# A change to a kernel

A Trainium2 kernel in raw Bass. Each change is traced through the code before it is run; then its result is given, and at the end why.

## The inputs

The reference program's inputs, by name, type and shape:

~~~text
L0_attn_x: float32 [1, 2048, 128]
L0_attn_Wq: float32 [128, 128]
L0_attn_Wk: float32 [128, 128]
L0_attn_Wv: float32 [128, 128]
L0_attn_Wqkv: float32 [384, 128]
L0_attn_bqkv: float32 [384]
L0_attn_Wop: float32 [32, 128]
L0_attn_W2: float32 [1, 32]
L0_attn_b2: float32 [1]
L0_ffn_Wqkv: float32 [6, 128, 3072]
L0_ffn_q_scale: float32 [6, 64]
L0_ffn_k_scale: float32 [6, 64]
L0_ffn_Wo: float32 [6, 1024, 128]
L0_ffn_ln_g: float32 [6, 128]
L0_ffn_ln_b: float32 [6, 128]
L0_ffn_W1: float32 [6, 128, 682]
L0_ffn_b1: float32 [6, 682]
L0_ffn_W2: float32 [6, 341, 128]
L0_ffn_b2: float32 [6, 128]
~~~

## The kernel

This version passes the check below. Parts that the changes do not touch are left out, as marked.

~~~python
from contextlib import ExitStack
import concourse.bass as bass
from concourse import mybir
F32 = mybir.dt.float32
I32 = mybir.dt.int32
BF16 = mybir.dt.bfloat16
ALU = mybir.AluOpType
ACT = mybir.ActivationFunctionType
AX = mybir.AxisListType.X
P = 128
L = 2048
D = 128
HALF = D // 2
TILES = L // P
DEPTH = 6
HEADS = 16
DH = 64
PAIRS = HEADS // 2
INNER = HEADS * DH
WIN = 32
WINS = P // WIN
SLOTS = 2 * WIN
HID = int(D * 4 * 2 / 3)
HCH = (HID + P - 1) // P
CHUNK = [min(P, HID - c * P) for c in range(HCH)]
UNITS = DEPTH * TILES
DUOS = UNITS // 2
W2T = 2 * P
PAD = WIN
EPS = 1e-5
QK_SCALE = 8.0
NEG = -1e30
MAGIC = float(0x5F3759DF - (1 << 22) - (1 << 31))
LP, LS, LG = 0, 1, 2
LYA, LYB, LC, LW1, LW2 = 4, 5, 6, 7, 8
STEPS = UNITS - 2 + LW2 + 1
GH = 4
GD = D // GH
LEARNED = 32
WINDOWS = (32.0, 64.0, 128.0, 256.0)
BIG = 1e18
class Step:
    def __init__(self, s, block):
        self.s, self.block = s, block
    def on(self, lag):
        return 0 <= self.s - lag < UNITS
    def par(self, lag):
        return (self.s - lag) % 2
    def tile(self, lag):
        return (self.s - lag) % TILES
    def layer(self, lag):
        return (self.s - lag) // TILES
    def count(self, lag, back=0):
        u = min(self.s - lag - back, UNITS - 1)
        return self.block * UNITS + max(u + 1, 0)
    def duo_on(self, lag):
        return (self.s - lag) % 2 == 0 and 0 <= (self.s - lag) // 2 < DUOS
    def duo(self, lag):
        return (self.s - lag) // 2
    def duo_col(self, lag):
        return PAD + self.duo(lag) % (TILES // 2) * W2T
    def duo_layer(self, lag):
        return self.duo(lag) // (TILES // 2)
    def duos(self, lag, back=0):
        return self.block * DUOS + max(self.duo(lag) - back + 1, 0)
    def roots(self):
        full = self.block * (UNITS + 3)
        return full + (self.s + 1 if self.s < UNITS else UNITS + (self.s - UNITS) // 2 + 1)
def wait(eng, sem, value):
    if value > 0:
        eng.wait_ge(sem, value)
def steps(block, body):
    for s in range(STEPS):
        body(Step(s, block))
def build(nc, x, fWqkv, fqs, fks, fWo, fg, fb, fW1, fb1, fW2, fb2,
          aWqT, aWqkvT, abqkT, abv, aWopT, aW2T, ab2,
          c_rope, c_decay, c_mask, c_ident, c_dist, out):
    vo_scr = nc.dram_tensor("vo_scr", (DEPTH, P, HEADS * D), F32, kind="Internal").ap()
    w1_scr = nc.dram_tensor("w1_scr", (DEPTH, P, 2 * HID), F32, kind="Internal").ap()
    ctx = ExitStack()
    with ctx:
        def sb(name, shape, dt=F32):
            return ctx.enter_context(nc.sbuf_tensor(name, shape, dt))
        def sem(name):
            return ctx.enter_context(nc.semaphore(name))
        x_res = sb("x_res", [P, TILES, D])
        stream = sb("stream", [P, PAD + L + 2])
# ... lines 88 to 90 left out
        ident = sb("ident", [P, P])
# ... lines 92 to 107 left out
        ARENA = 29000
        arena = sb("arena", [P, ARENA])
        used = [0]
        def carve(n):
            a = arena[:, used[0]:used[0] + n]
            used[0] += n
            assert used[0] <= ARENA, used[0]
            return a
        k_bd = [carve(PAIRS * 2 * (WIN + P)).rearrange("p (c e t) -> p c e t", c=PAIRS, e=2) for _ in range(2)]
        zeroed = used[0]
        x_win = [carve(WINS * D).rearrange("p (w d) -> p w d", w=WINS) for _ in range(2)]
        table = [carve(4 * DH) for _ in range(2)]
        stage0 = used[0]
        raw = [carve(INNER) for _ in range(2)]
# ... lines 122 to 124 left out
        q_t = carve(INNER)
        prob = carve(HEADS * SLOTS)
        prob_t = carve(INNER)
        g_t = [carve(HEADS * W2T).rearrange("p (h j t) -> p h j t", h=HEADS, j=2) for _ in range(2)]
# ... lines 129 to 145 left out
        f_wvt = [carve(INNER) for _ in range(2)]
# ... lines 147 to 179 left out
        def ln_out(n):
            return g_mask if n == 1 else ln_scratch
        A = ctx.enter_context(nc.psum_tensor("ps_a", [P, 1024], F32))
        T = [ctx.enter_context(nc.psum_tensor(f"ps_t{n}", [P, 512], F32)) for n in range(2)]
        S = ctx.enter_context(nc.psum_tensor("ps_s", [P, 1024], F32))
        H = [ctx.enter_context(nc.psum_tensor(f"ps_h{n}", [P, 512], F32)) for n in range(2)]
        def s_bank(k):
            return (A, S)[k // 2 % 2][:, k % 2 * 512:k % 2 * 512 + 512]
        def post_banks(g):
            return (T[0], T[1]) if g % 2 == 0 else (A[:, 0:512], A[:, 512:1024])
# ... lines 190 to 194 left out
        fold_in0, fold_in1, wvt_ps, wvt_sb, vo_ps, vo_act, vo_dve, bias_ps, w1g_done, fold_out0, fold_out1 = map(
            sem, "fold_in0 fold_in1 wvt_ps wvt_sb vo_ps vo_act vo_dve bias_ps w1g_done fold_out0 fold_out1".split())
        fold_in, fold_out = (fold_in0, fold_in1), (fold_out0, fold_out1)
# ... lines 198 to 201 left out
        (qt_ps, qt_sb, kt_ps, kt_sb, halo, scores_ps, max_done, sub_done, exp_done, sum_done, rsum_done, prob_done) = map(
            sem, ("qt_ps qt_sb kt_ps kt_sb halo scores_ps max_done sub_done exp_done sum_done rsum_done "
                  "prob_done").split())
        (xw_ps, xw_sb, pt_ps, pt_sb, mean_ps, mean_act, mean_dve) = map(
            sem, "xw_ps xw_sb pt_ps pt_sb mean_ps mean_act mean_dve".split())
        (y1_ps, res1, cen_ps, var_done, xn_done, xnt_ps, xnt_sb, h_ps, gelu_done, hid_done, y2_ps, res2) = map(
            sem, "y1_ps res1 cen_ps var_done xn_done xnt_ps xnt_sb h_ps gelu_done hid_done y2_ps res2".split())
        g_qin, g_qin_sb, g_relu_sb, g_qk_ps, g_q_sb, g_k_sb = map(
# ... lines 210 to 215 left out
        CONST_DMAS = 7 + 6 + 6
        G_DMAS = 8
        FOLD_DMAS = 3
        def weights_in(block, layer):
            first = 4 if block == 0 else 20 + 8
            return 16 * (first + 4 * max(layer - 1, 0))
        block = ctx.enter_context(nc.Block())
# ... lines 223 to 227 left out
            def load_fold(layer):
                par = layer % 2
                for dst, src in ((f_wv[par], fWqkv[layer][:, 2 * INNER:3 * INNER]),
                                 (f_wo[par].rearrange("p (c n) -> p c n", c=PAIRS),
                                  fWo[layer].rearrange("(c p) n -> p c n", p=P)),
                                 (f_w1[par], fW1[layer])):
                    sp.dma_start(dst, src).then_inc(fold_in[par], 16)
            def load_qk(layer):
                sp.dma_start(w_qk[:, layer % 2, :], fWqkv[layer][:, 0:2 * INNER]).then_inc(w_in, 16)
                sp.dma_start(w_2[:, layer % 2, :].rearrange("p (c n) -> p c n", c=HCH), fW2[layer]).then_inc(w_in, 16)
            def load_folded(layer):
                sp.dma_start(w_vo[:, layer % 2].rearrange("p h n -> p (h n)"), vo_scr[layer]).then_inc(w_in, 16)
                sp.dma_start(w_1[:, layer % 2, :], w1_scr[layer]).then_inc(w_in, 16)
# ... lines 241 to 274 left out
            def stack(blk):
                for layer in range(2, DEPTH):
                    sp.wait_ge(y2_ps, blk * DUOS + (layer - 1) * TILES // 2)
                    load_qk(layer)
                    load_folded(layer)
# ... lines 280 to 296 left out
        def _(pool):
            pool.memset(half_pow[:], -0.5).then_inc(misc_done, 1)
            def layer_norm_rstd(n):
                pool.wait_ge(ln_mv, n + 1)
                pool.tensor_scalar(rstd[:], mv[:, :, 1], EPS, None, ALU.add).then_inc(ln_rstd, 1)
                pool.wait_ge(ln_rstd, 2 * n + 1)
                pool.tensor_tensor(rstd[:], rstd[:], half_pow[:], ALU.pow).then_inc(ln_rstd, 1)
            def make_table(st, lag):
                wait(pool, t1_k, st.count(lag, 2))
                wait(pool, sw_k, st.count(lag, 2))
                pool.tensor_tensor(table[st.par(lag)], rope[:, st.tile(lag), :], qk_gain[:, st.layer(lag), :],
                                   ALU.mult).then_inc(table_ready, 1)
            def body(st):
                def swap_halves(n, raw_s, sw_s, used_s, used):
                    tab = table[st.par(LP)].rearrange("p (a h d) -> p a h d", a=4, h=2)[:, 2 * n + 1]
                    src = raw[n].rearrange("p (c h d) -> p c h d", h=2, d=DH // 2)
                    dst = swapped.rearrange("p (c h d) -> p c h d", h=2, d=DH // 2)
                    wait(pool, used_s, used)
                    pool.wait_ge(table_ready, st.count(LP))
                    pool.wait_ge(raw_s, st.count(LP))
                    for h in range(2):
                        last = pool.tensor_tensor(dst[:, :, h, :], src[:, :, 1 - h, :],
                                                  tab[:, h:h + 1, :].to_broadcast([P, HEADS, DH // 2]), ALU.mult)
                    last.then_inc(sw_s, 1)
                def add_swapped(n, sw_s, t1_s, add_s):
                    r = rot[n][st.par(LP)]
                    pool.wait_ge(sw_s, st.count(LP))
                    pool.wait_ge(t1_s, st.count(LP))
                    pool.tensor_tensor(r, r, swapped, ALU.add).then_inc(add_s, 1)
                def normalise(n, add_s, rot_s):
                    r = rot[n][st.par(LP)].rearrange("p (h d) -> p h d", d=DH)
                    pool.wait_ge(add_s, st.count(LP))
                    pool.wait_ge(root_done, st.roots())
                    pool.tensor_tensor(r, r, rn[st.par(LP)][:, n * HEADS:(n + 1) * HEADS].unsqueeze(2)
                                       .to_broadcast([P, HEADS, DH]), ALU.mult).then_inc(rot_s, 1)
# ... lines 332 to 346 left out
            def zero_blocks():
                pool.memset(arena[:, 0:zeroed], 0.0).then_inc(zero_done, 1)
# ... lines 349 to 364 left out
        def _(dve):
# ... lines 366 to 380 left out
            def post(n):
                for g in range(4):
                    dve.wait_ge(post_ps, 4 * n + g + 1)
                    for h, bank in enumerate(post_banks(g)):
                        dst = x_res[:, 4 * g:4 * g + 4, h * HALF:(h + 1) * HALF]
                        last = dve.scalar_tensor_tensor(dst, bank[:, 0:4 * HALF].rearrange("p (t d) -> p t d", t=4),
                                                        0.5, dst, ALU.mult, ALU.add)
                    last.then_inc(post_add, 1)
                dve.wait_ge(post_add, 4 * n + 4)
            root_steps = [0]
            def roots(st):
                a, b = (0 if st.on(LP) else 2 * HEADS), (2 * HEADS + 2 if st.duo_on(LC) else 2 * HEADS)
                half, t, r = (S[:, n * 64 + a:n * 64 + b] for n in range(3))
                y, u, dst = ny[:, a:b], nu[:, a:b], rn[st.s % 2][:, a:b]
                def chained(op):
                    op.then_inc(root_step, 1)
                    root_steps[0] += 1
                    dve.wait_ge(root_step, root_steps[0])
                if st.on(LP):
                    dve.wait_ge(red_q, st.count(LP))
                    dve.wait_ge(red_k, st.count(LP))
                    wait(dve, rot_k, st.count(LP, 2))
                    chained(dve.tensor_scalar(S[:, 0:2 * HEADS], ss[:, 0:2 * HEADS], 1e-24, 0.5, ALU.max, ALU.mult))
                if st.duo_on(LC):
                    dve.wait_ge(var_done, st.duos(LC))
                    chained(dve.tensor_scalar(S[:, 2 * HEADS:b], ss[:, 2 * HEADS:b], EPS, 0.5, ALU.add, ALU.mult))
                chained(dve.tensor_scalar(y.bitcast(I32), half.bitcast(I32), -0.5, MAGIC, ALU.mult, ALU.add))
                chained(dve.tensor_tensor(t, half, y, ALU.mult))
                chained(dve.tensor_tensor(t, t, y, ALU.mult))
                chained(dve.scalar_tensor_tensor(y, t, 1.5, y, ALU.subtract, ALU.mult))
                chained(dve.tensor_tensor(t, half, y, ALU.mult))
                chained(dve.tensor_tensor(r, t, y, ALU.mult))
                chained(dve.tensor_scalar(u, r, 1.5, -2.5, ALU.mult, ALU.add))
                chained(dve.tensor_tensor(t, r, u, ALU.mult))
                dve.scalar_tensor_tensor(dst, t, 1.875, y, ALU.add, ALU.mult).then_inc(root_done, 1)
            def body(st):
                s3 = S[:].rearrange("p (h k) -> p h k", k=SLOTS)
                def first_part(n, raw_s, turned, t1_s):
                    tab = table[st.par(LP)][:, 2 * n * DH:(2 * n + 1) * DH]
                    dve.wait_ge(raw_s, st.count(LP))
                    dve.wait_ge(table_ready, st.count(LP))
                    wait(dve, turned, 2 * st.count(LP, 2))
                    dve.tensor_tensor(rot[n][st.par(LP)].rearrange("p (h d) -> p h d", d=DH),
                                      A[:].rearrange("p (h d) -> p h d", d=DH),
                                      tab.unsqueeze(1).to_broadcast([P, HEADS, DH]), ALU.mult).then_inc(t1_s, 1)
                def sums(n, sq_s, red_s):
                    dve.wait_ge(sq_s, st.count(LP))
                    dve.tensor_reduce(ss[:, n * HEADS:(n + 1) * HEADS], square.rearrange("p (h d) -> p h d", d=DH),
                                      AX, ALU.add).then_inc(red_s, 1)
                def hidden(c):
                    k = CHUNK[c]
                    dve.wait_ge(gelu_done, HCH * st.duos(LW1, 1) + c + 1)
                    wait(dve, y2_ps, st.duos(LW1, 1))
                    dve.scalar_tensor_tensor(hid[0:k, c, :], H[0][0:k, 0:W2T], b1[0:k, st.duo_layer(LW1), c, 0:1],
                                             gelu[0:k, c, :], ALU.add, ALU.mult).then_inc(hid_done, 1)
                if st.duo_on(LC):
                    c0 = st.duo_col(LC)
                    dve.wait_ge(y1_ps, st.duos(LC))
                    lo, hi = stream[0:HALF, c0:c0 + W2T], stream[HALF:P, c0 + 1:c0 + 1 + W2T]
                    dve.tensor_tensor(lo, H[1][0:HALF, 0:W2T], lo, ALU.add)
                    dve.tensor_tensor(hi, H[1][HALF:P, 0:W2T], hi, ALU.add).then_inc(res1, 1)
                if st.on(LG):
                    dve.wait_ge(exp_done, st.count(LG))
                    dve.tensor_reduce(ssum, s3, AX, ALU.add).then_inc(sum_done, 1)
                    dve.wait_ge(sum_done, st.count(LG))
                    dve.reciprocal(rsum, ssum).then_inc(rsum_done, 1)
                    dve.wait_ge(rsum_done, st.count(LG))
                    wait(dve, pt_ps, 2 * st.count(LG, 1))
                    dve.tensor_tensor(prob.rearrange("p (h k) -> p h k", k=SLOTS), s3,
                                      rsum.unsqueeze(2).to_broadcast([P, HEADS, SLOTS]), ALU.mult)\
                       .then_inc(prob_done, 1)
                if st.on(LP):
                    first_part(0, raw_q, qt_ps, t1_q)
                    sums(0, sq_q, red_q)
                    first_part(1, raw_k, kt_ps, t1_k)
                if st.duo_on(LW2):
                    c0, b = st.duo_col(LW2), st.duo_layer(LW2)
                    dve.wait_ge(y2_ps, st.duos(LW2))
                    lo, hi = stream[0:HALF, c0:c0 + W2T], stream[HALF:P, c0 + 1:c0 + 1 + W2T]
                    dve.scalar_tensor_tensor(lo, H[0][0:HALF, W2T:2 * W2T], b2_col[0:HALF, b:b + 1], lo,
# ... lines 461 to 465 left out
                if st.on(LP) or st.duo_on(LC):
                    if st.on(LG):
                        dve.wait_ge(prob_done, st.count(LG))
                    roots(st)
                if st.duo_on(LC):
                    dve.wait_ge(root_done, st.roots())
                    wait(dve, xnt_ps, st.duos(LC, 1))
                    for j in range(2):
                        last = dve.tensor_scalar(xn[:, j * P:(j + 1) * P], H[0][:, j * P:(j + 1) * P],
                                                 rn[st.s % 2][:, 2 * HEADS + j:2 * HEADS + j + 1], None, ALU.mult)
                    last.then_inc(xn_done, 1)
                if st.on(LG):
                    u = st.s - LG
                    dve.wait_ge(mean_ps, 2 * st.count(LG))
                    dve.tensor_copy(g_t[u // 2 % 2][:, :, u % 2, HALF:P], A[:].rearrange("p (h t) -> p h t", t=HALF))\
                       .then_inc(mean_dve, 1)
                if st.duo_on(LW1):
                    hidden(0)
# ... lines 484 to 492 left out
            def start(n, blk):
                layer_norm(n)
                for g in range(4):
                    dve.wait_ge(ln_ps, 4 * n + g + 1)
                    c0 = PAD + g * 512
                    dve.tensor_copy(stream[0:HALF, c0:c0 + 512], T[g % 2][0:HALF, :])
                    dve.tensor_copy(stream[HALF:P, c0 + 1:c0 + 513], T[g % 2][HALF:P, :]).then_inc(ln_lo, 1)
                dve.memset(stream[:, 0:PAD], 0.0)
                dve.memset(stream[HALF:P, PAD:PAD + 1], 0.0).then_inc(stream_in, 1)
            def fold(layer):
                par = layer % 2
                dve.wait_ge(fold_in[par], 16 * FOLD_DMAS * (layer // 2 + 1))
                if layer >= 4:
                    dve.wait_ge(fold_out[par], 16 * 2 * (layer // 2))
                dst = w_1[:, layer, :] if layer < 2 else f_w1g[par]
                dve.tensor_scalar(dst, f_w1[par], ln_g[:, layer:layer + 1], None, ALU.mult).then_inc(w1g_done, 1)
                here = w_vo[:, layer] if layer < 2 else f_vo[par]
                here = here.rearrange("p (e c) n -> p e c n", e=2)[:, :, PAIRS // 2:PAIRS, :]
                dve.wait_ge(vo_ps, 2 * layer + 2)
                dve.tensor_copy(here, S[:].rearrange("p (e c n) -> p e c n", e=2, n=D)).then_inc(vo_dve, 1)
            dve.wait_ge(x_in, 64)
            dve.wait_ge(const_in, 16 * CONST_DMAS)
            dve.tensor_copy(mask[:], mask_in.rearrange("p (t k) -> p t k", t=2))
            dve.tensor_scalar(center[:], ident[:], -1.0 / D, None, ALU.add)
            dve.tensor_copy(ident_b[:], ident[:]).then_inc(cast_done, 1)
            start(0, 0)
            for layer in range(DEPTH):
                fold(layer)
            dve.wait_ge(bias_ps, DEPTH)
            hb = H[0][:, 0:DEPTH * HCH * 2].rearrange("p (l c e) -> p l c e", l=DEPTH, c=HCH)
            dve.tensor_tensor(b1[:, :, 0:2, :], hb[:, :, 0:2, :], b1_in[:, :, 0:2, :], ALU.add)
# ... lines 524 to 555 left out
            def mask_row(t, h):
                keys = L - t * P
                dve.tensor_scalar(g_mask[:, 0:keys], g_dist[:, 0:keys], g_thr[:, t, h:h + 1], -BIG,
                                  ALU.is_gt, ALU.mult).then_inc(g_msk, 1)
# ... lines 560 to 578 left out
            def evacuate(n, part):
                for gidx, w in tgroups[n][2 * part:2 * part + 2]:
                    if gidx % 2 == 1:
                        wait(dve, g_ops, n - 1)
                        dve.wait_ge(g_tps, gidx + 1)
                        c = gidx - tgroups[n][0][0]
                        dve.tensor_copy(g_pt[n % 2][:, c * 512:c * 512 + w], T[gidx % 2][:, 0:w]).then_inc(g_pt_dve, 1)
            def update(t):
                dve.wait_ge(g_ops2, t + 1)
                dve.wait_ge(g_exp, GH * (t + 1))
                b = t % 2
                dve.reciprocal(g_rs[:, GH * b:GH * b + GH], g_sum[:, GH * b:GH * b + GH]).then_inc(g_rsd, 1)
                dve.wait_ge(g_rsd, t + 1)
                for h in range(GH):
                    c = slice(h * GD, (h + 1) * GD)
                    last = dve.scalar_tensor_tensor(x_res[:, t, c], H[1][:, h * GD:(h + 1) * GD],
                                                    g_rs[:, GH * b + h:GH * b + h + 1], x_res[:, t, c],
                                                    ALU.mult, ALU.add)
                last.then_inc(g_upd, 1)
            UN = TILES * GH
# ... lines 599 to 614 left out
        def _(act):
            def body(st):
                def hidden(c):
                    k = CHUNK[c]
                    act.wait_ge(h_ps, HCH * st.duos(LW1, 1) + c + 1)
                    wait(act, hid_done, HCH * st.duos(LW1, 1))
                    act.activation(gelu[0:k, c, :], H[0][0:k, W2T:2 * W2T], ACT.Gelu,
                                   bias=b1[0:k, st.duo_layer(LW1), c, 1:2]).then_inc(gelu_done, 1)
                if st.on(LG):
                    act.wait_ge(sub_done, st.count(LG))
                    act.activation(S[:], S[:], ACT.Exp).then_inc(exp_done, 1)
                if st.on(LP):
                    act.wait_ge(proj_q, st.count(LP))
                    wait(act, sw_q, st.count(LP, 1))
                    wait(act, sq_q, st.count(LP, 1))
                    act.activation(raw[0], A[:], ACT.Copy).then_inc(raw_q, 1)
                if st.on(LS):
                    wait(act, scores_ps, st.count(LS, 1))
                    for n in range(2):
                        act.wait_ge(qt_ps, 2 * st.count(LS) - 1 + n)
                        act.activation(q_t[:, n * 512:(n + 1) * 512], T[n][:], ACT.Copy).then_inc(qt_sb, 1)
                if st.on(LP):
                    wait(act, red_k, st.count(LP, 1))
                    act.wait_ge(raw_q, st.count(LP))
                    act.activation(square, raw[0], ACT.Square).then_inc(sq_q, 1)
                if st.duo_on(LC):
                    act.wait_ge(cen_ps, st.duos(LC))
                    wait(act, root_done, st.roots() - 1)
                    for j in range(2):
                        last = act.activation(junk[:, j * P:(j + 1) * P], H[0][:, j * P:(j + 1) * P], ACT.Square, scale=float(D) ** -0.5,
                                              accum_out=ss[:, 2 * HEADS + j:2 * HEADS + j + 1])
                    last.then_inc(var_done, 1)
                if st.on(LG):
                    wait(act, mean_ps, 2 * st.count(LG, 1))
                    for n in range(2):
                        act.wait_ge(pt_ps, 2 * st.count(LG) - 1 + n)
                        act.activation(prob_t[:, n * 512:(n + 1) * 512], T[n][:], ACT.Copy).then_inc(pt_sb, 1)
                if st.duo_on(LW1):
                    act.wait_ge(xnt_ps, st.duos(LW1))
                    wait(act, h_ps, HCH * st.duos(LW1, 1))
                    act.activation(xn_t, H[0][:, 0:W2T], ACT.Copy).then_inc(xnt_sb, 1)
                if st.on(LP):
                    act.wait_ge(proj_k, st.count(LP))
                    wait(act, sw_k, st.count(LP, 1))
                    wait(act, sq_k, st.count(LP, 1))
                    act.activation(raw[1], A[:], ACT.Copy).then_inc(raw_k, 1)
                    act.wait_ge(red_q, st.count(LP))
                    act.wait_ge(raw_k, st.count(LP))
                    act.activation(square, raw[1], ACT.Square).then_inc(sq_k, 1)
                if st.on(LS):
                    act.wait_ge(zero_done, st.block + 1)
                    wait(act, scores_ps, st.count(LS, 2))
                    wait(act, halo, st.count(LS, 2))
                    for n in range(2):
                        act.wait_ge(kt_ps, 2 * st.count(LS) - 1 + n)
                        for e in range(2):
                            r = slice(e * DH, (e + 1) * DH)
                            last = act.activation(k_bd[st.par(LS)][r, 4 * n:4 * n + 4, e, WIN:WIN + P],
                                                  T[n][r, :].rearrange("p (c t) -> p c t", c=4), ACT.Copy)
                        last.then_inc(kt_sb, 1)
                if st.on(LG):
                    u = st.s - LG
                    wait(act, y1_ps, st.block * DUOS + u // 2 - 1)
                    if u == 0 and st.block == 0:
                        for n in range(2):
                            act.wait_ge(fold_out[n], 16 * DEPTH)
                    act.wait_ge(mean_ps, 2 * st.count(LG) - 1)
                    act.activation(g_t[u // 2 % 2][:, :, u % 2, 0:HALF], A[:].rearrange("p (h t) -> p h t", t=HALF),
                                   ACT.Copy).then_inc(mean_act, 1)
                if st.duo_on(LW1):
                    hidden(0)
                if st.on(LP):
                    act.wait_ge(xw_ps, st.count(LP))
                    wait(act, mean_ps, 2 * st.count(LP, 2))
                    act.activation(x_win[st.par(LP)].rearrange("p w d -> p (w d)"), T[0][:], ACT.Copy)\
                       .then_inc(xw_sb, 1)
                if st.duo_on(LW1):
                    hidden(1)
                    hidden(2)
            def fold(layer):
                par = layer % 2
                wait(act, vo_ps, 2 * (layer - 1))
                for n in range(2):
                    act.wait_ge(wvt_ps, 2 * layer + n + 1)
                    act.activation(f_wvt[par][:, n * 512:(n + 1) * 512], T[n][:], ACT.Copy).then_inc(wvt_sb, 1)
                if layer >= 4:
                    act.wait_ge(fold_out[par], 16 * 2 * (layer // 2))
                here = w_vo[:, layer] if layer < 2 else f_vo[par]
                here = here.rearrange("p (e c) n -> p e c n", e=2)[:, :, 0:PAIRS // 2, :]
                act.wait_ge(vo_ps, 2 * layer + 1)
                act.activation(here, A[:].rearrange("p (e c n) -> p e c n", e=2, n=D), ACT.Copy).then_inc(vo_act, 1)
            for layer in range(DEPTH):
                fold(layer)
            act.wait_ge(misc_done, 2)
            steps(0, body)
            for g in range(4):
                act.wait_ge(ln_ps, 4 + g + 1)
                act.activation(g_xt[:, g * 512:(g + 1) * 512], T[g % 2][:], ACT.Copy).then_inc(ln_lo, 1)
            for g in range(4):
                bank = A[:, (g % 2) * 512:(g % 2) * 512 + 512]
                act.wait_ge(g_qin, g + 1)
                act.activation(g_in[:, g * 512:(g + 1) * 512], bank, ACT.Copy).then_inc(g_qin_sb, 1)
                act.activation(g_relu[:, g * 512:(g + 1) * 512], bank, ACT.Relu).then_inc(g_relu_sb, 1)
            act.wait_ge(g_zero, 1)
# ... lines 719 to 732 left out
            UN = TILES * GH
            def evacuate(n, part):
                for gidx, w in tgroups[n][2 * part:2 * part + 2]:
                    if gidx % 2 == 0:
                        wait(act, g_ops, n - 1)
                        act.wait_ge(g_tps, gidx + 1)
                        c = gidx - tgroups[n][0][0]
                        act.activation(g_pt[n % 2][:, c * 512:c * 512 + w], T[0][:, 0:w], ACT.Copy)\
                           .then_inc(g_pt_act, 1)
# ... lines 742 to 761 left out
        def _(pe):
            def ln_transposes(n):
                if n == 0:
                    pe.wait_ge(const_in, 16 * CONST_DMAS)
                for g in range(4):
                    if g >= 2 or n:
                        wait(pe, ln_lo, 4 * n + g - 1)
                    pe.wait_ge(ln_norm, 4 * n + g + 1)
                    for k in range(4):
                        t = 4 * g + k
                        last = pe.transpose(T[g % 2][:, k * P:(k + 1) * P], ln_out(n)[:, t * D:(t + 1) * D], ident[:])
                    last.then_inc(ln_ps, 1)
            def post(n):
                wait(pe, res2, (n + 1) * DUOS)
                for g in range(4):
                    if g >= 2 or n:
                        wait(pe, post_add, 4 * n + g - 1)
                    for k in range(4):
                        c0 = PAD + (4 * g + k) * P
                        lo, hi = post_banks(g)
                        pe.transpose(lo[:, k * HALF:(k + 1) * HALF], stream[0:HALF, c0:c0 + P], ident[0:HALF, 0:HALF])
                        last = pe.transpose(hi[:, k * HALF:(k + 1) * HALF], stream[HALF:P, c0 + 1:c0 + P + 1],
                                            ident[HALF:P, HALF:P])
                    last.then_inc(post_ps, 1)
            def fold(layer):
# ... lines 787 to 800 left out
                for half, bank in enumerate((A, S)):
                    pe.wait_ge(wvt_sb, 2 * layer + half + 1)
                    wait(pe, (vo_act, vo_dve)[half], layer)
                    for c in range(4 * half, 4 * half + 4):
                        for e in range(2):
# ... lines 806 to 810 left out
            def body(st):
                def transposes(src, s):
                    for n in range(2):
                        for c in range(4 * n, 4 * n + 4):
                            last = pe.transpose(T[n][:, c % 4 * P:(c % 4 + 1) * P], src[:, c * P:(c + 1) * P], ident[:])
                        last.then_inc(s, 1)
                def project(part, sem_out):
                    c0 = PAD + st.tile(LP) * P
                    for n in range(2):
                        off = part * INNER + n * 512
                        last = pe.matmul(A[:, n * 512:(n + 1) * 512], stream[:, c0:c0 + P],
                                         w_qk[:, st.layer(LP) % 2, off:off + 512], start=True, stop=True)
                    last.then_inc(sem_out, 1)
                def means(half):
                    u = st.s - LG
                    for w in (2 * half, 2 * half + 1):
                        for e in range(2):
                            r = slice(e * DH, (e + 1) * DH)
                            dst = A[:, e * 512:(e + 1) * 512].rearrange("p (c t) -> p c t", c=PAIRS)
                            src = prob_t.rearrange("p (c t) -> p c t", c=PAIRS)
                            last = pe.matmul(dst[:, :, w % 2 * WIN:(w % 2 + 1) * WIN], x_win[u % 2][r, w, :],
                                             src[r, :, w * WIN:(w + 1) * WIN], start=True, stop=True)
                    last.then_inc(mean_ps, 1)
                def mixed(lag, heads):
                    d = st.duo(lag)
                    for h in heads:
                        last = pe.matmul(H[1][:, 0:W2T], w_vo[:, st.duo_layer(lag) % 2, h, :],
                                         g_t[d % 2][:, h].rearrange("p j t -> p (j t)"),
                                         start=(h == 0), stop=(h == HEADS - 1))
                    if heads[-1] == HEADS - 1:
                        last.then_inc(y1_ps, 1)
                def hidden(c):
                    k = CHUNK[c]
                    for e in range(2):
                        off = e * HID + c * P
                        last = pe.matmul(H[0][0:k, e * W2T:(e + 1) * W2T], w_1[:, st.duo_layer(LW1) % 2, off:off + k],
                                         xn_t, start=True, stop=True)
                    last.then_inc(h_ps, 1)
                if st.on(LP):
                    if st.tile(LP) == 0:
                        pe.wait_ge(w_in, weights_in(st.block, st.layer(LP)))
                    if st.layer(LP) > 0:
                        pe.wait_ge(res2, st.block * DUOS + (st.s - TILES) // 2 + 1)
                    wait(pe, t1_k, st.count(LP, 1))
                    wait(pe, mean_dve, st.count(LG, 1))
                    project(0, proj_q)
                if st.on(LS):
                    pe.wait_ge(rot_q, st.count(LS))
                    pe.wait_ge(xw_sb, st.count(LS))
                    wait(pe, kt_sb, 2 * st.count(LS, 1))
                    transposes(rot[0][st.par(LS)], qt_ps)
                if st.duo_on(LC):
                    pe.wait_ge(res1, st.duos(LC))
                    wait(pe, hid_done, HCH * st.duos(LC, 1))
                    for j in range(2):
                        c0 = st.duo_col(LC) + j * P
# ... lines 867 to 869 left out
                if st.duo_on(LW1):
                    pe.wait_ge(xn_done, st.duos(LW1))
                    for j in range(2):
                        last = pe.transpose(H[0][:, j * P:(j + 1) * P], xn[:, j * P:(j + 1) * P], ident[:])
                    last.then_inc(xnt_ps, 1)
                if st.duo_on(LYA):
                    pe.wait_ge(mean_act, st.block * UNITS + 2 * st.duo(LYA) + 2)
                    pe.wait_ge(mean_dve, st.block * UNITS + 2 * st.duo(LYA) + 2)
                    wait(pe, res1, st.duos(LYA, 1))
                    mixed(LYA, range(0, 4))
                if st.duo_on(LYB):
                    mixed(LYB, range(8, 12))
                if st.on(LG):
                    pe.wait_ge(prob_done, st.count(LG))
                    pe.wait_ge(qt_sb, 2 * st.count(LS))
                    pe.wait_ge(kt_sb, 2 * st.count(LS, 1))
                    transposes(prob, pt_ps)
                if st.on(LP):
                    pe.wait_ge(t1_q, st.count(LP))
                    project(1, proj_k)
                if st.on(LS):
                    pe.wait_ge(rot_k, st.count(LS))
                    pe.wait_ge(qt_sb, 2 * st.count(LS))
                    wait(pe, pt_sb, 2 * st.count(LG))
                    transposes(rot[1][st.par(LS)], kt_ps)
                if st.duo_on(LW2):
                    pe.wait_ge(hid_done, HCH * st.duos(LW2))
                    if st.duo_on(LC):
                        pe.wait_ge(var_done, st.duos(LC))
                    for c in range(HCH):
                        last = pe.matmul(H[0][:, W2T:2 * W2T], w_2[0:CHUNK[c], st.duo_layer(LW2) % 2, c * D:(c + 1) * D],
                                         hid[0:CHUNK[c], c, :], start=(c == 0), stop=(c == HCH - 1))
                    last.then_inc(y2_ps, 1)
                if st.duo_on(LW1):
                    pe.wait_ge(xnt_sb, st.duos(LW1))
                    hidden(0)
                if st.on(LG):
                    for n in range(2):
                        pe.wait_ge(pt_sb, 2 * st.count(LG) - 1 + n)
                    pe.wait_ge(xw_sb, st.count(LG))
                    wait(pe, t1_k, st.count(LP))
                    wait(pe, mean_dve, st.count(LG, 1))
                    means(0)
                if st.duo_on(LYA):
                    mixed(LYA, range(4, 6))
                if st.duo_on(LYB):
                    mixed(LYB, range(12, 14))
                if st.on(LG):
                    pe.wait_ge(mean_act, st.count(LG))
                    means(1)
                if st.on(LP):
                    if st.on(LS):
                        pe.wait_ge(kt_sb, 2 * st.count(LS))
                    for w in range(WINS):
                        c0 = PAD + st.tile(LP) * P + (w - 1) * WIN
                        for e in range(2):
                            last = pe.matmul(T[0][e * SLOTS:(e + 1) * SLOTS, w * D:(w + 1) * D],
                                             stream[:, c0:c0 + SLOTS], ident[:], start=True, stop=True)
                    last.then_inc(xw_ps, 1)
                if st.duo_on(LW1):
                    pe.wait_ge(hid_done, HCH * st.duos(LW1, 1) + 1)
                    hidden(1)
                if st.on(LS):
                    wait(pe, prob_done, st.count(LS, 1))
                    wait(pe, root_done, st.roots())
                    for n in range(2):
                        pe.matmul(S[:, n * 512:(n + 1) * 512], ident_b[:],
                                  mask[:, min(st.tile(LS), 1):min(st.tile(LS), 1) + 1, :].to_broadcast([P, 8, SLOTS]),
                                  start=True, stop=True)
                    wait(pe, halo, st.count(LS, 1))
                    for n in range(2):
                        pe.wait_ge(kt_sb, 2 * st.count(LS) - 1 + n)
                        for c in range(4 * n, 4 * n + 4):
                            for w in range(WINS):
                                last = pe.matmul(S[w * WIN:(w + 1) * WIN, c * P:(c + 1) * P],
                                                 q_t[:, c * P + w * WIN:c * P + (w + 1) * WIN],
                                                 k_bd[st.par(LS)][:, c, :, w * WIN:w * WIN + SLOTS],
                                                 start=False, stop=True, skip_group_check=True)
                    last.then_inc(scores_ps, 1)
                if st.duo_on(LYA):
                    mixed(LYA, range(6, 8))
                if st.duo_on(LYB):
                    mixed(LYB, range(14, 16))
                if st.duo_on(LW1):
                    pe.wait_ge(hid_done, HCH * st.duos(LW1, 1) + 2)
                    hidden(2)
            ln_transposes(0)
            pe.wait_ge(cast_done, 1)
            pe.wait_ge(ln_lo, 4)
            for layer in range(DEPTH):
                fold(layer)
            pe.wait_ge(vo_act, DEPTH)
            pe.wait_ge(vo_dve, DEPTH)
            pe.wait_ge(misc_done, 2)
            pe.wait_ge(w1g_done, DEPTH)
            pe.wait_ge(stream_in, 1)
            steps(0, body)
# ... lines 967 to 1002 left out
            UN = TILES * GH
            done = [0]
            def transpose_groups(m, part):
                first = tgroups[m][0][0]
                for gidx, w in tgroups[m][2 * part:2 * part + 2]:
                    if gidx >= 2:
                        pe.wait_ge(g_pt_act if gidx % 2 == 0 else g_pt_dve, gidx // 2)
                    c = gidx - first
                    for k in range(w // P):
                        last = pe.transpose(T[gidx % 2][:, k * P:(k + 1) * P],
                                            g_s[m % 2][:, c * 512 + k * P:c * 512 + (k + 1) * P], ident[:])
                    last.then_inc(g_tps, 1)
# ... lines 1015 to 1058 left out
def constants():
    import numpy as np
    half = np.arange(0, DH, 2, dtype=np.float32)
# ... lines 1062 to 1071 left out
    decay = np.tile(base ** (P // (WIN // 2)), 4).astype(np.float32)[:, None]
# ... lines 1073 to 1080 left out
def kernel(**inputs):
# ... lines 1082 to 1098 left out
    args = {k: nc.dram_tensor(k, v.shape, mybir.dt.from_np(v.dtype), kind="ExternalInput").ap()
            for k, v in arrays.items()}
    out = nc.dram_tensor("out", (1, L, D), F32, kind="ExternalOutput").ap()
# ... lines 1102 to 1105 left out
~~~

## The check

Each version is built for the chip and then run in the instruction-level simulator with its race detector on. The run must end, and the outputs must be finite and agree with the reference within bounds. A version can fail by a data race, a semaphore race, a deadlock, NaN or inf, wrong values, a read of memory that it has not written, or a refusal by the build. The simulator fills memory that was never written with NaN and refuses most reads of bytes that still belong to an earlier tile.

## Change 1, to the kernel above

~~~diff
--- before.py
+++ after.py
@@ -115,7 +115,7 @@
             return a
         k_bd = [carve(PAIRS * 2 * (WIN + P)).rearrange("p (c e t) -> p c e t", c=PAIRS, e=2) for _ in range(2)]
         zeroed = used[0]
-        x_win = [carve(WINS * D).rearrange("p (w d) -> p w d", w=WINS) for _ in range(2)]
+        x_win = [carve(2 * D).rearrange("p (k d) -> p k d", k=2) for _ in range(2)]
         table = [carve(4 * DH) for _ in range(2)]
         stage0 = used[0]
         raw = [carve(INNER) for _ in range(2)]
@@ -180,7 +180,8 @@
         def ln_out(n):
             return g_mask if n == 1 else ln_scratch
         A = ctx.enter_context(nc.psum_tensor("ps_a", [P, 1024], F32))
-        T = [ctx.enter_context(nc.psum_tensor(f"ps_t{n}", [P, 512], F32)) for n in range(2)]
+        TT = ctx.enter_context(nc.psum_tensor("ps_t", [P, 1024], F32))
+        T = [TT[:, n * 512:(n + 1) * 512] for n in range(2)]
         S = ctx.enter_context(nc.psum_tensor("ps_s", [P, 1024], F32))
         H = [ctx.enter_context(nc.psum_tensor(f"ps_h{n}", [P, 512], F32)) for n in range(2)]
         def s_bank(k):
@@ -202,8 +203,8 @@
         (qt_ps, qt_sb, kt_ps, kt_sb, halo, scores_ps, max_done, sub_done, exp_done, sum_done, rsum_done, prob_done) = map(
             sem, ("qt_ps qt_sb kt_ps kt_sb halo scores_ps max_done sub_done exp_done sum_done rsum_done "
                   "prob_done").split())
-        (xw_ps, xw_sb, pt_ps, pt_sb, mean_ps, mean_act, mean_dve) = map(
-            sem, "xw_ps xw_sb pt_ps pt_sb mean_ps mean_act mean_dve".split())
+        (xw_ps, xw_sb, pt_sb, mean_ps, mean_act, mean_dve) = map(
+            sem, "xw_ps xw_sb pt_sb mean_ps mean_act mean_dve".split())
         (y1_ps, res1, cen_ps, var_done, xn_done, xnt_ps, xnt_sb, h_ps, gelu_done, hid_done, y2_ps, res2) = map(
             sem, "y1_ps res1 cen_ps var_done xn_done xnt_ps xnt_sb h_ps gelu_done hid_done y2_ps res2".split())
         g_qin, g_qin_sb, g_relu_sb, g_qk_ps, g_q_sb, g_k_sb = map(
@@ -445,10 +446,12 @@
                     dve.wait_ge(sum_done, st.count(LG))
                     dve.reciprocal(rsum, ssum).then_inc(rsum_done, 1)
                     dve.wait_ge(rsum_done, st.count(LG))
-                    wait(dve, pt_ps, 2 * st.count(LG, 1))
                     dve.tensor_tensor(prob.rearrange("p (h k) -> p h k", k=SLOTS), s3,
                                       rsum.unsqueeze(2).to_broadcast([P, HEADS, SLOTS]), ALU.mult)\
                        .then_inc(prob_done, 1)
+                    dve.wait_ge(prob_done, st.count(LG))
+                    wait(dve, mean_ps, st.count(LG, 1))
+                    dve.transpose(prob_t, prob).then_inc(pt_sb, 1)
                 if st.on(LP):
                     first_part(0, raw_q, qt_ps, t1_q)
                     sums(0, sq_q, red_q)
@@ -476,8 +479,9 @@
                     last.then_inc(xn_done, 1)
                 if st.on(LG):
                     u = st.s - LG
-                    dve.wait_ge(mean_ps, 2 * st.count(LG))
-                    dve.tensor_copy(g_t[u // 2 % 2][:, :, u % 2, HALF:P], A[:].rearrange("p (h t) -> p h t", t=HALF))\
+                    dve.wait_ge(mean_ps, st.count(LG))
+                    dve.tensor_copy(g_t[u // 2 % 2][:, :, u % 2, HALF:P].rearrange("p h (w t) -> p w h t", t=WIN),
+                                    TT[:].rearrange("p (w h t) -> p w h t", w=2, t=WIN))\
                        .then_inc(mean_dve, 1)
                 if st.duo_on(LW1):
                     hidden(0)
@@ -632,7 +636,7 @@
                     wait(act, scores_ps, st.count(LS, 1))
                     for n in range(2):
                         act.wait_ge(qt_ps, 2 * st.count(LS) - 1 + n)
-                        act.activation(q_t[:, n * 512:(n + 1) * 512], T[n][:], ACT.Copy).then_inc(qt_sb, 1)
+                        act.activation(q_t[:, n * 512:(n + 1) * 512], T[n], ACT.Copy).then_inc(qt_sb, 1)
                 if st.on(LP):
                     wait(act, red_k, st.count(LP, 1))
                     act.wait_ge(raw_q, st.count(LP))
@@ -644,11 +648,6 @@
                         last = act.activation(junk[:, j * P:(j + 1) * P], H[0][:, j * P:(j + 1) * P], ACT.Square, scale=float(D) ** -0.5,
                                               accum_out=ss[:, 2 * HEADS + j:2 * HEADS + j + 1])
                     last.then_inc(var_done, 1)
-                if st.on(LG):
-                    wait(act, mean_ps, 2 * st.count(LG, 1))
-                    for n in range(2):
-                        act.wait_ge(pt_ps, 2 * st.count(LG) - 1 + n)
-                        act.activation(prob_t[:, n * 512:(n + 1) * 512], T[n][:], ACT.Copy).then_inc(pt_sb, 1)
                 if st.duo_on(LW1):
                     act.wait_ge(xnt_ps, st.duos(LW1))
                     wait(act, h_ps, HCH * st.duos(LW1, 1))
@@ -678,15 +677,15 @@
                     if u == 0 and st.block == 0:
                         for n in range(2):
                             act.wait_ge(fold_out[n], 16 * DEPTH)
-                    act.wait_ge(mean_ps, 2 * st.count(LG) - 1)
-                    act.activation(g_t[u // 2 % 2][:, :, u % 2, 0:HALF], A[:].rearrange("p (h t) -> p h t", t=HALF),
-                                   ACT.Copy).then_inc(mean_act, 1)
+                    act.wait_ge(mean_ps, st.count(LG))
+                    act.activation(g_t[u // 2 % 2][:, :, u % 2, 0:HALF].rearrange("p h (w t) -> p w h t", t=WIN),
+                                   A[:].rearrange("p (w h t) -> p w h t", w=2, t=WIN), ACT.Copy).then_inc(mean_act, 1)
                 if st.duo_on(LW1):
                     hidden(0)
                 if st.on(LP):
                     act.wait_ge(xw_ps, st.count(LP))
-                    wait(act, mean_ps, 2 * st.count(LP, 2))
-                    act.activation(x_win[st.par(LP)].rearrange("p w d -> p (w d)"), T[0][:], ACT.Copy)\
+                    wait(act, mean_ps, st.count(LP, 2))
+                    act.activation(x_win[st.par(LP)].rearrange("p k d -> p (k d)"), H[1][:, W2T:2 * W2T], ACT.Copy)\
                        .then_inc(xw_sb, 1)
                 if st.duo_on(LW1):
                     hidden(1)
@@ -696,7 +695,7 @@
                 wait(act, vo_ps, 2 * (layer - 1))
                 for n in range(2):
                     act.wait_ge(wvt_ps, 2 * layer + n + 1)
-                    act.activation(f_wvt[par][:, n * 512:(n + 1) * 512], T[n][:], ACT.Copy).then_inc(wvt_sb, 1)
+                    act.activation(f_wvt[par][:, n * 512:(n + 1) * 512], T[n], ACT.Copy).then_inc(wvt_sb, 1)
                 if layer >= 4:
                     act.wait_ge(fold_out[par], 16 * 2 * (layer // 2))
                 here = w_vo[:, layer] if layer < 2 else f_vo[par]
@@ -821,15 +820,14 @@
                         last = pe.matmul(A[:, n * 512:(n + 1) * 512], stream[:, c0:c0 + P],
                                          w_qk[:, st.layer(LP) % 2, off:off + 512], start=True, stop=True)
                     last.then_inc(sem_out, 1)
-                def means(half):
+                def means():
                     u = st.s - LG
-                    for w in (2 * half, 2 * half + 1):
-                        for e in range(2):
-                            r = slice(e * DH, (e + 1) * DH)
-                            dst = A[:, e * 512:(e + 1) * 512].rearrange("p (c t) -> p c t", c=PAIRS)
-                            src = prob_t.rearrange("p (c t) -> p c t", c=PAIRS)
-                            last = pe.matmul(dst[:, :, w % 2 * WIN:(w % 2 + 1) * WIN], x_win[u % 2][r, w, :],
-                                             src[r, :, w * WIN:(w + 1) * WIN], start=True, stop=True)
+                    src = prob_t.rearrange("p (h k t) -> p k h t", h=HEADS, k=2)
+                    for k in range(2):
+                        for w in range(WINS):
+                            r = slice(w * WIN, (w + 1) * WIN)
+                            dst = (A, TT)[w // 2][:, w % 2 * 512:(w % 2 + 1) * 512]
+                            last = pe.matmul(dst, x_win[u % 2][r, k, :], src[r, k], start=(k == 0), stop=(k == 1))
                     last.then_inc(mean_ps, 1)
                 def mixed(lag, heads):
                     d = st.duo(lag)
@@ -852,11 +850,11 @@
                     if st.layer(LP) > 0:
                         pe.wait_ge(res2, st.block * DUOS + (st.s - TILES) // 2 + 1)
                     wait(pe, t1_k, st.count(LP, 1))
-                    wait(pe, mean_dve, st.count(LG, 1))
+                    wait(pe, mean_act, st.count(LG, 1))
                     project(0, proj_q)
                 if st.on(LS):
                     pe.wait_ge(rot_q, st.count(LS))
-                    pe.wait_ge(xw_sb, st.count(LS))
+                    wait(pe, mean_dve, st.count(LG, 1))
                     wait(pe, kt_sb, 2 * st.count(LS, 1))
                     transposes(rot[0][st.par(LS)], qt_ps)
                 if st.duo_on(LC):
@@ -879,18 +877,12 @@
                     mixed(LYA, range(0, 4))
                 if st.duo_on(LYB):
                     mixed(LYB, range(8, 12))
-                if st.on(LG):
-                    pe.wait_ge(prob_done, st.count(LG))
-                    pe.wait_ge(qt_sb, 2 * st.count(LS))
-                    pe.wait_ge(kt_sb, 2 * st.count(LS, 1))
-                    transposes(prob, pt_ps)
                 if st.on(LP):
                     pe.wait_ge(t1_q, st.count(LP))
                     project(1, proj_k)
                 if st.on(LS):
                     pe.wait_ge(rot_k, st.count(LS))
                     pe.wait_ge(qt_sb, 2 * st.count(LS))
-                    wait(pe, pt_sb, 2 * st.count(LG))
                     transposes(rot[1][st.par(LS)], kt_ps)
                 if st.duo_on(LW2):
                     pe.wait_ge(hid_done, HCH * st.duos(LW2))
@@ -904,27 +896,24 @@
                     pe.wait_ge(xnt_sb, st.duos(LW1))
                     hidden(0)
                 if st.on(LG):
-                    for n in range(2):
-                        pe.wait_ge(pt_sb, 2 * st.count(LG) - 1 + n)
+                    pe.wait_ge(pt_sb, st.count(LG))
                     pe.wait_ge(xw_sb, st.count(LG))
                     wait(pe, t1_k, st.count(LP))
+                    wait(pe, kt_sb, 2 * st.count(LS))
+                    wait(pe, mean_act, st.count(LG, 1))
                     wait(pe, mean_dve, st.count(LG, 1))
-                    means(0)
+                    means()
                 if st.duo_on(LYA):
                     mixed(LYA, range(4, 6))
                 if st.duo_on(LYB):
                     mixed(LYB, range(12, 14))
-                if st.on(LG):
-                    pe.wait_ge(mean_act, st.count(LG))
-                    means(1)
-                if st.on(LP):
-                    if st.on(LS):
-                        pe.wait_ge(kt_sb, 2 * st.count(LS))
-                    for w in range(WINS):
-                        c0 = PAD + st.tile(LP) * P + (w - 1) * WIN
-                        for e in range(2):
-                            last = pe.matmul(T[0][e * SLOTS:(e + 1) * SLOTS, w * D:(w + 1) * D],
-                                             stream[:, c0:c0 + SLOTS], ident[:], start=True, stop=True)
+                if st.on(LP):
+                    if st.duo_on(LC):
+                        pe.wait_ge(res1, st.duos(LC))
+                    c0 = PAD + st.tile(LP) * P
+                    for k in range(2):
+                        last = pe.transpose(H[1][:, W2T + k * D:W2T + (k + 1) * D],
+                                            stream[:, c0 - WIN + k * WIN:c0 - WIN + k * WIN + P], ident[:])
                     last.then_inc(xw_ps, 1)
                 if st.duo_on(LW1):
                     pe.wait_ge(hid_done, HCH * st.duos(LW1, 1) + 1)
@@ -946,6 +935,8 @@
                                                  k_bd[st.par(LS)][:, c, :, w * WIN:w * WIN + SLOTS],
                                                  start=False, stop=True, skip_group_check=True)
                     last.then_inc(scores_ps, 1)
+                if st.on(LP):
+                    pe.wait_ge(xw_sb, st.count(LP))
                 if st.duo_on(LYA):
                     mixed(LYA, range(6, 8))
                 if st.duo_on(LYB):
~~~

### Trace

1. The diff, in order.
- `x_win` shrinks from four windows of D to `[P, 2, D]` per buffer.
- `T` becomes two bank-sized slices of one `TT` [P, 1024].
- Semaphore `pt_ps` goes.
- DVE gains `dve.transpose(prob_t, prob)` with one `pt_sb` increment.
- `mean_ps` counts one per tile; the DVE copy into `g_t` now reads `TT` and takes windows 2 and 3.
- ACT loses the two `prob_t` copies; its `g_t` copy reads `A` for windows 0 and 1; `x_win` comes from `H[1][:, 256:512]`.
- PE: `means()` has eight K=32 matmuls; the prob transposes go; waits on `mean_act`, `mean_dve`, `kt_sb` move; the window gather becomes two transposes into `H[1]`; an `xw_sb` wait precedes the last `mixed` part.

2. `TT` takes 4 KiB, two banks, as the two old T tensors did. PSUM is A 2, TT 2, S 2, H 2: 8 banks. The part carved from the arena shrinks by 2 * (512 - 256) = 512 floats. Space closes.

3. Is the block transpose the right one? The Trainium skill (VectorE) says that DVE transposes 32×32 blocks independently. `prob` row w*32+i, column h*64+k*32+j goes to `prob_t` row w*32+j, column h*64+k*32+i. Both dimensions divide by 32, and both operands are in SBUF. `src[r, k]` then holds key j of half k across 16 heads and 32 queries, 512 columns. This is the intended block.

4. Does `x_win` match it? Row w*32+j of transpose k holds stream column c0-32+32k+32w+j. The old gather for window w began at c0+(w-1)*32, with slot 32k+j: the same column. The last column is c0+127, as before. Closed.

5. Are the row tiles safe? w = 0..3 write A bank 0, A bank 1, TT bank 0 and TT bank 1. Each row tile has its own bank, so the PSUM collision between row tiles does not arise. In each bank k=0 starts and k=1 stops, with other banks between. Closed.

6. Who orders A and TT? `project(0)` waits for `mean_act` of the previous mean tile; Q transposes wait for `mean_dve`. `means()` waits for `t1_k` (A's DVE reader, behind `raw_k`), for `kt_sb` (TT's last ACT reader), and for both earlier `g_t` copies. At s=2, u=0: `pt_sb` >= 1, `xw_sb` >= 1, `t1_k` >= 3, `kt_sb` >= 4, matching increments through LP tile 2 and LS tile 1. At s=97, u=95, the counts clamp to 96 tiles: `kt_sb` needs 192. Reachable.

7. Is `prob_t` or `x_win` overwritten early? At s=3 the DVE transpose waits for `mean_ps` >= 1, so tile 0's means are complete. `x_win[0]` for tile 2 at s=2 waits for `count(LP, 2)` = 1, also tile 0's means. The `prob` read after write is covered by `dve.wait_ge(prob_done, ...)`. Closed.

8. Can the moved waits form a cycle? In a full step, PE means need ACT's K copy; that needs K transposes and the previous scores, both earlier on PE. ACT's x_win copy follows its `mean_act` and `hidden(0)`, whose PE producers precede the xw transposes. DVE's `hidden(0)` follows `mean_dve`, also fed by means already issued. PE waits for `xw_sb` only after scores, and ACT needs nothing from that later PE part before incrementing it. No cycle is visible.

9. Is there a simultaneous access to H[1]? DVE reads the y1 half and increments `res1`; PE waits for it before the xw write when `duo_on(LC)`. ACT reads columns 256:512, and PE waits for `xw_sb` before `mixed(..., range(6, 8))` or `range(14, 16)`. The engine order is closed.

10. Do written-bits survive in H[1]? At s=4, LYA duo 0 runs heads 0..3 and 4..5, with `start=(h == 0)`. Then the xw `pe.transpose` writes H[1][:, 256:512] before heads 6..7. The Trainium skill (PSUM) says a starting write clears bits of the whole 2 KiB bank for the quadrants written, and that a second such group makes the first group's next matmul overwrite. Both outputs span all 128 partitions of the bank. The transpose call's default flag is not printed, but if it starts a group, head 6 overwrites the sum of heads 0..5. At s=5 the same interruption falls between heads 13 and 14, leaving only 14 and 15. A group check might object; none is printed that decides this.

11. Which head lands in which `g_t` slot? Scores write columns `c * P` with `k_bd[...][:, c, :, ...]`, so column = c*128+e*64+slot. Under `(h k t)` with 64 columns per h, h = 2c+e. Old means wrote `A[:, e * 512:...]` with `(c t)`, so old `g_t` slot was e*8+c. New means keep 2c+e through both copies' `p (w h t)`.

12. Does anything downstream follow the new order? `fold` views `w_vo[:, layer]` as `"p (e c) n -> p e c n"`, e outermost, and that view is unchanged. `mixed` pairs `w_vo[..., h, :]` with `g_t[d % 2][:, h]`, unchanged. Some PE fold lines are left out, but the passing version paired `w_vo` slot e*8+c with the mean of pair c, half e, and no hunk touches the fold's `w_vo` views. Slot 1 of `w_vo` belongs to c=1, e=0, head 2; slot 1 of `g_t` now holds c=0, e=1, head 1. Slot 8 of `w_vo` is head 1 and meets head 8. Only slots 0 and 15 agree. This error is finite, on every schedule, in all six layers.

13. Remaining: the 4-D views of `g_t` have strides 32, 256, 1 and match A and TT in shape [P, 2, 16, 32]; queries of window w land at w%2*32 in each half. Values are written before being read.

14. Two faults stand. The head permutation against `w_vo` is certain; the bank-wide clear inside the open `mixed` group is very likely. Both give finite, badly wrong attention outputs with no ordering fault, so the comparison with the reference is expected to fail. A refusal by a group check remains the smaller alternative.

Verdict before the run: it gives wrong values (chance of passing: 3 in 100).

### Result

The version failed with a data race.

~~~text
RaceCondition: Single-core race (core 0)
WRITE(arena) without proper synchronization with prior op READ(arena) that updates fold_out0 to 80, but this WRITE only waited on fold_out0 >= 64. The prior op is SDMA packets on HWDGE queue of SP (qSPDynamicHW) engines 0,1,2,3,4,5,6,7,8,9,10,11,12,13,14,15 (#53 on engine 0).
Prior Instruction I-128 :  SP DMACopy wait:S[w1g_done]>=5 out=[dt.float32@vo_scr_set+1048576:[[2048, 128], [1, 2048]]] in=[dt.float32@arena_set+17408:[[29000, 128], [1, 2048]]] queue=qSPDynamicHW mode=Copy oob_is_err=True cce_op=AluOpType.bypass single_packet=False ant_dge_precooked=True  update:S[fold_out0]+=16
Current Instruction I-5807 : DVE TensorCopy wait:S[mean_ps]>=1 out=[dt.float32@arena_set+17472:[[29000, 128], [32, 2], [256, 16], [1, 32]]] in=[dt.float32@ps_t_set:[[1024, 128], [1, 1024]]]  update:S[mean_dve]++1
~~~

## Trying a fix

The DVE copy I-5807 writes `arena` at 17472, inside 17408..19455, which SP store I-128 reads for layer 4. I-128 raises `fold_out0` to 80; DVE is known only past 64, from `fold(4)`. Formerly ACT waited for 16 * DEPTH = 96 before `mean_act`, PE's second means waited for `mean_act`, and DVE for their increment. Dropping that PE wait and merging the counts removed this chain. DVE itself must wait for both `fold_out` semaphores, as ACT does at its twin copy. Steps 10, 11 and 12 name separate faults, mended too: window transposes interrupt the open `H[1]` group, so they move to `T[0]` after `kt_sb` and `mean_dve`; `mixed` must select `w_vo` slot h % 2 * PAIRS + h // 2 for natural head h.

~~~diff
--- before.py
+++ after.py
@@ -480,4 +480,7 @@
                 if st.on(LG):
                     u = st.s - LG
+                    if u == 0 and st.block == 0:
+                        for n in range(2):
+                            dve.wait_ge(fold_out[n], 16 * DEPTH)
                     dve.wait_ge(mean_ps, st.count(LG))
                     dve.tensor_copy(g_t[u // 2 % 2][:, :, u % 2, HALF:P].rearrange("p h (w t) -> p w h t", t=WIN),
@@ -686,5 +689,5 @@
                     act.wait_ge(xw_ps, st.count(LP))
                     wait(act, mean_ps, st.count(LP, 2))
-                    act.activation(x_win[st.par(LP)].rearrange("p k d -> p (k d)"), H[1][:, W2T:2 * W2T], ACT.Copy)\
+                    act.activation(x_win[st.par(LP)].rearrange("p k d -> p (k d)"), T[0][:, 0:2 * D], ACT.Copy)\
                        .then_inc(xw_sb, 1)
                 if st.duo_on(LW1):
@@ -833,5 +836,5 @@
                     d = st.duo(lag)
                     for h in heads:
-                        last = pe.matmul(H[1][:, 0:W2T], w_vo[:, st.duo_layer(lag) % 2, h, :],
+                        last = pe.matmul(H[1][:, 0:W2T], w_vo[:, st.duo_layer(lag) % 2, h % 2 * PAIRS + h // 2, :],
                                          g_t[d % 2][:, h].rearrange("p j t -> p (j t)"),
                                          start=(h == 0), stop=(h == HEADS - 1))
@@ -909,9 +912,9 @@
                     mixed(LYB, range(12, 14))
                 if st.on(LP):
-                    if st.duo_on(LC):
-                        pe.wait_ge(res1, st.duos(LC))
+                    wait(pe, kt_sb, 2 * st.count(LS))
+                    wait(pe, mean_dve, st.count(LG))
                     c0 = PAD + st.tile(LP) * P
                     for k in range(2):
-                        last = pe.transpose(H[1][:, W2T + k * D:W2T + (k + 1) * D],
+                        last = pe.transpose(T[0][:, k * D:(k + 1) * D],
                                             stream[:, c0 - WIN + k * WIN:c0 - WIN + k * WIN + P], ident[:])
                     last.then_inc(xw_ps, 1)
~~~

Each parity's six stores end at 96, so DVE's copy follows every store. `T[0]` is free after `kt_sb` and `mean_dve`; the kept `xw_sb` wait protects it before the next Q transposes. The new PE wait risks a cycle, but DVE's copy needs only producers issued earlier in the printed code. Head pairing and the `H[1]` accumulation now match the old result. Left-out lines and another hidden ordering fault remain the main risk; a pass is more likely than not. Chance of passing: 80 in 100.

The patched version passed the check.

The run confirms the whole patched version in the check (not run on a chip), not each hunk alone: the head order and the move out of `H[1]` were never tested separately. The `fold_out` wait cures the race by real ordering. The patch gives up the `H[1]` placement of the window transposes and their overlap with DVE's mean copy, since `T[0]` now needs `mean_dve` first. The lines that place most of the fold buffers in `arena` are left out, so the printed code cannot show that no other fold-storage write lacks a wait; that rests on the passing run, which reports no other race.

## Why change 1 failed

The deciding rule is that a compute engine's write must be ordered after the completion of an outstanding DMA that reads the same bytes. It comes from the message; the Trainium skill's DMA page adds that only the full completion count means that all data has landed. Before the change, ACT's one-time wait protected both copies, because DVE needed the second half's increment. A chip could store a corrupted layer 4 `vo_scr`; whether the timing would expose it is not run.

The trace in hindsight. Step 6 asked who orders A and TT, but no step asked who orders the destination of the DVE copy. Step 1 reduced the loss to "waits on `mean_act`, `mean_dve`, `kt_sb` move", although the wait between the two halves was deleted. Step 14 then claimed "no ordering fault", which is false.

The printed ACT line `act.wait_ge(fold_out[n], 16 * DEPTH)` before its first `g_t` copy signals that `g_t` reuses fold storage. Following the new `mean_ps` wait backwards from DVE would have found no such wait.

Steps 11 and 12, the head order, hold by the printed code. The bank clearing of step 10 was conditional on the unprinted transpose flag.

To carry over. When split work is merged and a cross-engine wait between the halves is deleted, trace every one-time wait it carried to the other engine, including those that guard the destination's reused storage against outstanding DMAs.
